# A change to a kernel

A Trainium2 kernel in raw Bass. Each change is traced through the code before it is run; then its result is given, and at the end why.

## The inputs

From the reference program:

~~~python
kernel_name = 'mk_recurrent_d1_jaxref_r8_fd75f4'
~~~

The reference program's inputs, by name, type and shape:

~~~text
L0_attn_hidden: float32 [2, 1024, 128]
L0_attn_norm1_w: float32 [128]
L0_attn_norm2_w: float32 [128]
L0_attn_g_wq: float32 [128, 128]
L0_attn_g_kv_down: float32 [128, 32]
L0_attn_g_k_up: float32 [32, 32]
L0_attn_g_v_up: float32 [32, 32]
L0_attn_g_wo: float32 [128, 128]
L0_attn_l_wq: float32 [128, 128]
L0_attn_l_wk: float32 [128, 32]
L0_attn_l_wv: float32 [128, 32]
L0_attn_l_wo: float32 [128, 128]
L0_ffn_router_weight: float32 [8, 128]
L0_ffn_router_bias: float32 [8]
L0_ffn_gate_up_proj: float32 [8, 512, 128]
L0_ffn_gate_up_proj_bias: float32 [8, 512]
L0_ffn_down_proj: float32 [8, 128, 256]
L0_ffn_down_proj_bias: float32 [8, 128]
~~~

## The kernel

This version passes the check below. Parts that the changes do not touch are left out, as marked.

~~~python
import concourse.bass as bass
from concourse import mybir
from contextlib import ExitStack
B, S, D = 2, 1024, 128
T = S // 128
H, KVH, HD = 16, 4, 8
J = H // KVH
WIN = 32
E, I = 8, 256
TOPK = 4
LIMIT, ALPHA = 7.0, 1.702
LN_EPS, RMS_EPS = 1e-5, 1e-6
HEADS = H + KVH
QK = HEADS * HD
PROJ = QK + KVH * HD
PARTS = 4
QKSCALE = 64.0
EXP_SCALE = 1.0 / (QKSCALE * QKSCALE * HD ** 0.5)
MAGIC = float(0x5F3759DF)
CH = 512
NCH = S // CH
IT = I // 128
WSCALE = 32.0
ACC = WSCALE * WSCALE
HU = NCH * E * IT
UNITS = [(b, t, kt) for b in range(B) for t in range(T) for kt in [t] + list(range(t))]
NU, NG = len(UNITS), len(UNITS) // B
ENDS = {u: UNITS[u][0] * T + UNITS[u][1] for u in range(NU) if u + 1 == NU or UNITS[u + 1][:2] != UNITS[u][:2]}
LAG = 2
TURNS = {}
for end, tile in sorted(ENDS.items()):
    TURNS[max([end + 3] + [step + 2 * LAG for step in TURNS])] = tile
STAGES = [(b, ph) for ph in ("g", "l") for b in range(B)]
HT = T // 2
HH = HT * HEADS
LJ = 5 * T - 1
NL = 5
Q_STEPS = ("stats", "std", "norm", "xT", "project0", "project1", "logits", "rope", "newton1", "newton2",
           "rotate", "split", "kT", "qT0", "qT1")
R_STEPS = ("compare", "max", "rank", "choose", "weigh", "wT0", "wT1")
NW = (4 * E + 2 * E) // 4
NGUW = E
def local_job(t, k):
    return 5 * t + k - (1 if t > 0 else 0)
def schedule():
    def spread(main, side):
        out, at = [], 0
        for i, m in enumerate(main):
            to = (i + 1) * len(side) // len(main)
            out += [m] + side[at:to]
            at = to
        return out
    def Q(qh, first="stats", last="qT1"):
        return [("Q", qh, k) for k in Q_STEPS[Q_STEPS.index(first):Q_STEPS.index(last) + 1]]
    def R(b, first="compare", last="wT1"):
        return [("R", b, k) for k in R_STEPS[R_STEPS.index(first):R_STEPS.index(last) + 1]]
    def G(lo, hi):
        return [("G", u) for u in range(lo, hi)]
    def result(b):
        return [("O", b * NCH + c) for c in range(NCH)]
    steps = []
    weights = [("W", n) for n in range(NW + 1)]
    steps += Q(0, "stats", "xT") + spread(Q(0, "project0"), weights)
    steps += Q(1, "stats", "norm")
    between = [[] for _ in range(NU + 1)]
    def place(at, groups):
        for i, group in enumerate(groups):
            between[at + i] += group
    def one_by_one(items):
        return [[item] for item in items]
    place(0, one_by_one(Q(1, "xT", "project1")) + [Q(1, "logits", "rope"), Q(1, "newton1", "newton2"), Q(1, "rotate", "split"), []]
          + one_by_one(Q(1, "kT")))
    place(5, [Q(2, "stats", "stats"), Q(2, "std", "std"), [], Q(2, "norm", "norm")])
    at = 10
    for qh in range(2, 6):
        if qh == 4:
            place(NG, one_by_one(R(0, "wT0")))
            at = NG + 2
        place(at, one_by_one(Q(qh, "xT", "project1") + (Q(qh, "logits", "logits") if qh < 4 else []) + Q(qh, "rope", "split")) + [[]]
              + one_by_one(Q(qh, "kT")))
        length = 13 if qh < 4 else 12
        if qh < 5:
            place(at + length - 5, one_by_one(Q(qh + 1, "stats", "std")) + [[], Q(qh + 1, "norm", "norm")])
        if qh in (3, 5):
            place(at, one_by_one(R(qh // 4, "compare", "weigh")))
        at += length
    place(at, one_by_one(R(1, "wT0")))
    for u in range(-1, NU):
        steps += [("G", u)] + between[u + 1]
    fills = []
    for n in range(B * HU + 2):
        fills += [("F", n, 0), ("F", n, 1)]
        g, r = divmod(n - 2, E * IT)
        if n >= 2 and r == E * IT - 1:
            fills += [("Y", g, 0), ("Y", g, 1)]
    local = [[("L", t, k) for k in range(NL)] for t in range(B * T + 1)]
    first = spread(sum(local[:T], []), Q(6) + Q(7))
    others = G(NU, max(TURNS) + 2 * LAG + 1) + first + local[T] + result(0) + sum(local[T + 1:], [])
    steps += spread(fills, others)
    steps += result(B - 1)
    return steps
def gated_attention_moe_kernel(nc, hidden, n1, n2, g_wq, g_kvd, g_ku, g_vu, g_wo, l_wq, l_wk, l_wv, l_wo,
                               r_w, r_b, gu_w, gu_b, dn_w, dn_b, c32, c16, out):
    fp32, fp16, i32 = mybir.dt.float32, mybir.dt.float16, mybir.dt.int32
    ALU = mybir.AluOpType
    ACT = mybir.ActivationFunctionType
    AXX = mybir.AxisListType.X
    SCHEDULE = schedule()
    ctx = ExitStack()
    with ctx:
        def sb(name, shape, dt=fp32):
            return ctx.enter_context(nc.sbuf_tensor(name, shape, dt))
        def sem(name):
            return ctx.enter_context(nc.semaphore(name))
        k32 = sb("k32", [128, c32.shape[1]])
        ident = k32[:, 0:128]
# ... lines 117 to 138 left out
        xT = sb("xT", [128, HT * 128])
# ... lines 140 to 146 left out
        qk = sb("qk", [128, HH, HD])
        rot = sb("rot", [128, HH, HD])
        rtmp = sb("rtmp", [128, HH, HD])
        sq = sb("sq", [128, HH, HD])
        msq = sb("msq", [128, HH])
        rn = sb("rn", [128, HH])
        stk = sb("stk", [128, HH, PARTS, HD], fp16)
        qT = sb("qT", [128, B, T, J * 128], fp16)
        kz = sb("kz", [128, B, KVH, S], fp16)
        v = sb("v", [128, B, T, KVH, 32])
        P = sb("P", [128, 3, KVH * 512])
        Pp = sb("Pp", [128, 2, 512])
        oT = sb("oT", [128, 2, 512])
        on = sb("on", [128, 2, 128])
        onT = sb("onT", [128, 2, 128])
        rec = sb("rec", [128, 2, H])
        lg = sb("lg", [128, B, T, E])
        pair_gt = sb("pair_gt", [128, T * E * E])
        pair_eq = sb("pair_eq", [128, T * E * E])
        rank = sb("rank", [128, T * E])
        cw = sb("cw", [128, T, E])
        mx = sb("mx", [128, 2, T])
        wT = sb("wT", [E, B, S])
        wb = sb("wb", [128, E, CH])
        gate = sb("gate", [128, 2, CH])
        sig = sb("sig", [128, 2, CH])
        up = sb("up", [128, 2, CH])
        aw = sb("aw", [128, 2, CH])
        yT = sb("yT", [128, CH])
        ys = sb("ys", [128, T, D])
        staging = P[:, :, :].rearrange("p a b -> p (a b)")
        gu_in = staging[:, 0:4 * E * 128].rearrange("p (m d) -> p m d", d=128)
        dn_in = staging[:, 4 * E * 128:6 * E * 128].rearrange("p (e i) -> p e i", i=I)
        ps = ctx.enter_context(nc.psum_tensor("ps", [128, 4096], fp32))
        def bank(i, n=1):
            return ps[:, i * 512:(i + n) * 512]
        PAIR = [bank(0, 2), bank(4, 2)]
        OB = [bank(2), bank(6)]
        M = bank(3)
        SIDE = bank(7)
        LS, LO = bank(0), bank(2)
        RING = [bank(4), bank(5), bank(6)]
        Y = bank(7)
        def q_banks(qh):
            if qh == 0:
                return [bank(0), bank(1), bank(2), bank(3), bank(0), bank(1), bank(2)]
            return [SIDE if qh < 6 else bank(1)] * 7
        w_dram = nc.dram_tensor("combine_rows", [B, E, S], fp32, kind="Internal").ap()
# ... lines 195 to 206 left out
        s_xn = sem("normed")
        s_xtp = sem("x_transposed")
        s_xts = sem("xT_written")
        s_xh = sem("x_hi_written")
        s_xl = sem("x_lo_written")
        s_prj = sem("projected")
        s_pev = sem("projection_evacuated")
        s_sq = sem("squares_done")
        s_cos = sem("rope_cos_done")
        s_sin = sem("rope_sin_done")
        s_rot = sem("rotated")
        s_spl = sem("parts_split")
        s_stk = sem("parts_stacked")
        s_kt = sem("k_transposed")
        s_kTs = sem("kT_written")
        s_qt = sem("q_transposed")
        s_qTs = sem("qT_written")
        s_lg = sem("logits_done")
        s_lgs = sem("logits_written")
        s_lx = sem("logits_shifted")
        s_le = sem("logits_exp")
# ... lines 228 to 235 left out
        s_pv = sem("pv_done")
# ... lines 237 to 240 left out
        s_o = sem("o_evacuated")
# ... lines 242 to 265 left out
        def _(sp):
            def load_x(b, h):
                sp.dma_start(xs[:, b, h * HT:(h + 1) * HT, :],
                             hidden[b, h * HT * 128:(h + 1) * HT * 128, :].rearrange("(t p) d -> p t d", p=128)).then_inc(s_x[2 * b + h], 16)
# ... lines 270 to 285 left out
            for g in range(B * NCH):
# ... lines 287 to 291 left out
                for half in range(2):
# ... lines 293 to 295 left out
                    sp.dma_start(wb[:, es, :], w_dram[b, es, c * CH:(c + 1) * CH].rearrange("(o e) s -> o e s", o=1)
                                 .to_broadcast([128, E // 2, CH])).then_inc(s_wb[half], 16)
                done = [g - NCH, g - NCH + 1] if c == 0 and g > 0 else [g - 1, g] if g == B * NCH - 1 else []
                for r in done:
                    sp.wait_ge(s_out, r + 1)
                    rb_, rc = divmod(r, NCH)
                    sp.dma_start(out[rb_, rc * CH:(rc + 1) * CH, :].rearrange("(t p) d -> p t d", p=128),
                                 ys[:, rc * CH // 128:(rc + 1) * CH // 128, :]).then_inc(s_st, 16)
            sp.wait_ge(s_st, B * NCH * 16)
        @block.tensor
        def _(pe):
            pe.wait_ge(s_prep, 8 * 16)
            nc.tensor.transpose(SIDE[0:32, 0:128], kvd[:, :], ident).then_inc(s_pw, 1)
            nc.tensor.transpose(SIDE[:, 192:192 + E], rw_in[:, :], ident[0:E, 0:E]).then_inc(s_pw, 1)
            pe.wait_ge(s_pe_, 2)
            nc.tensor.matmul(SIDE[:, 128:192], kvdT[:, :], kvu[:, :], start=True, stop=True).then_inc(s_pw, 1)
            def weights(n):
                if n == 0:
                    pe.wait_ge(s_ffn, 4 * 16)
                    pe.wait_ge(s_pe_, 4)
                    nc.tensor.transpose(SIDE[:, 256:256 + 4 * E], gub_in[:, :], ident[0:4 * E, 0:4 * E]).then_inc(s_pw, 1)
                if n >= NW:
                    return
# ... lines 319 to 327 left out
            def qkv(qh, k):
# ... lines 329 to 331 left out
                if k == "xT":
# ... lines 333 to 342 left out
                    if qh == 6:
                        pe.wait_ge(s_ex, 2 * NU)
                    for i in range(HT):
                        last = nc.tensor.transpose(XT[:, i * 128:(i + 1) * 128], x[:, b, h * HT + i, :], ident)
                    last.then_inc(s_xtp, 1)
                if k in ("project0", "project1"):
                    i = int(k[-1])
                    if i == 0:
                        pe.wait_ge(s_xts, qh + 1)
                        if qh == 0:
                            pe.wait_ge(s_pe_, 4)
# ... lines 354 to 357 left out
                    for j in range(2):
                        last = nc.tensor.matmul((PR0, PR1)[i][:, j * PROJ:(j + 1) * PROJ], xT[:, (2 * i + j) * 128:(2 * i + j + 1) * 128],
                                                wproj[ph][:, :], start=True, stop=True)
                    last.then_inc(s_prj, 1)
                if k == "logits" and ph == "g":
                    pe.wait_ge(s_pev, 2 * qh + 2)
                    for i in range(HT):
                        last = nc.tensor.matmul(LG[:, i * E:(i + 1) * E], xT[:, i * 128:(i + 1) * 128], rwT[:, :],
                                                start=True, stop=True)
                    last.then_inc(s_lg, 1)
                def turn(dst, t, head):
                    return nc.tensor.transpose(dst, stk[:, t * HEADS + head:t * HEADS + head + KVH, :, :].rearrange("p a b d -> p (a b d)"),
                                               k16[:, :])
                if k == "kT":
                    pe.wait_ge(s_stk, qh + 1)
                    if qh == 0:
                        pe.wait_ge(s_att, 7 * 16)
# ... lines 375 to 386 left out
            def router(b, k):
                if k in ("wT0", "wT1"):
                    i = int(k[-1])
                    if i == 0:
                        pe.wait_ge(s_cw, b + 1)
                        pe.wait_ge(s_qTs, 8 + 4 * b)
                    else:
                        pe.wait_ge(s_wts, 2 * b + 1)
                    for j in range(HT):
                        last = nc.tensor.transpose(SIDE[0:E, j * 128:(j + 1) * 128], cw[:, i * HT + j, :], ident)
                    last.then_inc(s_wtp, 1)
            def scores(u, part):
                b, t, kt = UNITS[u]
                if kt == t and t in (0, HT) and part == 0:
                    pe.wait_ge(s_kTs, 2 * b + 1 + t // HT)
                    pe.wait_ge(s_qTs, 2 * (2 * b + 1 + t // HT))
                if u == 0 and part == 1:
                    pe.wait_ge(s_te, NW)
                    pe.wait_ge(s_tl, NGUW)
                if u > 0:
                    pe.wait_ge(s_ex, 2 * u + part - 1)
                for c in (2 * part, 2 * part + 1):
                    last = nc.tensor.matmul(PAIR[part][:, (c % 2) * 512:(c % 2 + 1) * 512], kz[:, b, c, kt * 128:(kt + 1) * 128],
                                            qT[:, b, t, :], start=True, stop=True)
                last.then_inc(s_sc, 1)
            def pv(u):
                b, t, kt = UNITS[u]
                p = b * T + t
                first = kt == t
                if first and p >= 2:
                    pe.wait_ge(s_o, p - 1)
                pe.wait_ge(s_ex, 2 * u + 2)
                if first:
                    pe.wait_ge(s_mk, 2 * p + 2)
                for c in range(KVH):
                    last = nc.tensor.matmul(OB[p % 2][32 * c:32 * c + 32, :], v[:, b, kt, c, :], P[:, u % 3, c * 512:(c + 1) * 512],
                                            start=first, stop=u in ENDS)
                last.then_inc(s_pv, 1)
            def o_transpose(p):
                if p > 0:
                    pe.wait_ge(s_x1, p)
                pe.wait_ge(s_o, p + 1)
                for j in range(J):
                    last = nc.tensor.transpose(M[:, j * 128:(j + 1) * 128], oT[:, p % 2, j * 128:(j + 1) * 128], ident)
                last.then_inc(s_ot, 1)
            def on_transpose(p):
                pe.wait_ge(s_on, p + 1)
                nc.tensor.transpose(M[:, 0:128], on[:, p % 2, :], ident).then_inc(s_ont, 1)
            def project_out(p):
                pe.wait_ge(s_ons, p + 1)
                nc.tensor.matmul(M[:, 128:256], onT[:, p % 2, :], wo["g" if p < B * T else "l"][:, :], start=True, stop=True).then_inc(s_wo, 1)
            def global_step(u):
                if u - 2 * LAG in TURNS:
                    project_out(TURNS[u - 2 * LAG])
                if u + 1 < NU:
                    scores(u + 1, 0)
                if u - LAG in TURNS:
                    on_transpose(TURNS[u - LAG])
                if 0 <= u - 1 < NU:
                    pv(u - 1)
                if u in TURNS:
                    o_transpose(TURNS[u])
                if u + 1 < NU:
                    scores(u + 1, 1)
            def local_scores(lt, k):
                b, t = divmod(lt, T)
                n = b * LJ + local_job(t, k)
                if n == 0:
                    pe.wait_ge(s_ex, 2 * NU)
                else:
                    pe.wait_ge(s_lex, n)
# ... lines 458 to 469 left out
            def local_pv(lt):
                b, t = divmod(lt, T)
                pe.wait_ge(s_o, B * T + lt)
                pe.wait_ge(s_lmk, b * LJ + local_job(t, 4 if t else 3) + 1)
                for c in range(KVH):
                    last = nc.tensor.matmul(LO[32 * c:32 * c + 32, :], v[:, b, t, c, :], P[:, lt % 3, c * 512:(c + 1) * 512],
                                            start=True, stop=t == 0)
                if t > 0:
                    for c in range(KVH):
                        last = nc.tensor.matmul(LO[32 * c:32 * c + 32, :].rearrange("p (j q) -> p j q", q=128)[:, :, 0:WIN],
                                                v[:, b, t - 1, c, :], Pp[:, lt % 2, c * 128:(c + 1) * 128], start=False, stop=True)
                last.then_inc(s_lpv, 1)
            def local_step(lt, k):
                if lt < B * T and (k < 4 or lt % T):
                    local_scores(lt, k)
                if lt > 0:
                    p = B * T + lt - 1
                    if k == 1:
                        local_pv(lt - 1)
                    if k == 2:
                        o_transpose(p)
                    if k == 3:
                        on_transpose(p)
                    if k == 4:
                        project_out(p)
            def ffn(n, part):
                g, r = divmod(n, E * IT)
                e, i = divmod(r, IT)
                b, x0 = g // NCH, (g % NCH) * CH
                def hidden(quarter, m, done):
                    if m >= 3:
                        pe.wait_ge(s_gs if (m - 3) % 2 == 0 else s_us, (m - 3) // 2 + 1)
                    for w, src in ((guh, xh), (guh, xl), (gul, xh)):
                        last = nc.tensor.matmul(RING[m % 3], w[:, 4 * e + quarter, :], src[:, b, x0:x0 + CH],
                                                start=(w, src) == (guh, xh), stop=w is gul)
                    last.then_inc(done, 1)
                if n == 0 and part == 0:
                    pe.wait_ge(s_ex, 2 * NU)
                if n % HU == 0 and n < B * HU and part == 0:
                    pe.wait_ge(s_xl, 2 * b + 2)
                    pe.wait_ge(s_xh, 2 * b + 2)
                if n < B * HU and part == 0:
                    if n == 1:
                        pe.wait_ge(s_o, B * T)
                    hidden(i, 2 * n, s_g)
                if n < B * HU and part == 1:
                    hidden(IT + i, 2 * n + 1, s_u)
                if n >= 2 and part == 1:
                    g, r = divmod(n - 2, E * IT)
                    if r == 0 and g > 0:
                        pe.wait_ge(s_yd, g)
                    if n == 2:
                        pe.wait_ge(s_qTs, 12)
                        pe.wait_ge(s_wts, 4)
                    pe.wait_ge(s_aw, n - 1)
                    nc.tensor.matmul(Y, dnT[:, r, :], aw[:, n % 2, :], start=r == 0, stop=False).then_inc(s_dn, 1)
                    if r == E * IT - 1:
                        c = g % NCH
                        nc.tensor.matmul(Y, dnb[:, :], wT[:, g // NCH, c * CH:(c + 1) * CH], start=False, stop=True).then_inc(s_y, 1)
            def y_back(g, k):
                if k == 1:
                    pe.wait_ge(s_ys, g + 1)
                    for i in range(CH // 128):
                        last = nc.tensor.transpose(Y[:, i * 128:(i + 1) * 128], yT[:, i * 128:(i + 1) * 128], ident)
                    last.then_inc(s_yt, 1)
# ... lines 535 to 539 left out
        def _(act):
            def weights(n):
                if n >= NW:
                    return
                act.wait_ge(s_tp, n + 1)
                if n < NGUW:
                    nc.scalar.activation(guh[:, 4 * n:4 * n + 4, :].rearrange("p a b -> p (a b)"), RING[n % 3], ACT.Copy,
                                         scale=WSCALE).then_inc(s_te, 1)
                else:
                    m = 4 * (n - NGUW)
                    nc.scalar.activation(dnT[:, m:m + 4, :].rearrange("p a b -> p (a b)"), RING[n % 3], ACT.Copy,
                                         scale=0.5).then_inc(s_te, 1)
            def qkv(qh, k):
                q, h = divmod(qh, 2)
                b, ph = STAGES[q]
                banks = q_banks(qh)
                if k == "xT":
                    act.wait_ge(s_xtp, qh + 1)
                    if qh > 0:
                        act.wait_ge(s_prj, 2 * qh)
                        act.wait_ge(s_lg, min(qh, 2 * B))
                        act.wait_ge(s_xl, min(qh, 2 * B))
                    nc.scalar.activation(xT[:, :], banks[0], ACT.Copy).then_inc(s_xts, 1)
                if k == "project0" and ph == "g":
                    act.wait_ge(s_xts, qh + 1)
                    nc.scalar.activation(xh[:, b, h * HT * 128:(h + 1) * HT * 128], xT[:, :], ACT.Copy, scale=WSCALE).then_inc(s_xh, 1)
                if k in ("qT0", "qT1") and qh in (0, 6, 7):
                    i = int(k[-1])
                    act.wait_ge(s_qt, 2 * qh + i + 1)
                    if qh == 6:
                        act.wait_ge(s_pv, NU)
                    t = h * HT + 2 * i
                    nc.scalar.activation(qT[:, b, t:t + 2, :].rearrange("p a b -> p (a b)"), banks[5 + i].bitcast(fp16),
                                         ACT.Copy).then_inc(s_qTs, 1)
            def router(b, k):
                if k == "rank":
                    act.wait_ge(s_lx, b + 1)
                    if b > 0:
                        act.wait_ge(s_wts, 2 * b)
                    nc.scalar.activation(cw[:, :, :], lg[:, b, :, :], ACT.Exp).then_inc(s_le, 1)
            def global_step(u):
                if 0 <= u < NU:
                    for part in range(2):
                        act.wait_ge(s_sc, 2 * u + part + 1)
                        if part == 0 and u >= 3:
                            act.wait_ge(s_pv, u - 2)
                        nc.scalar.activation(P[:, u % 3, part * 1024:(part + 1) * 1024], PAIR[part], ACT.Exp,
                                             scale=EXP_SCALE).then_inc(s_ex, 1)
            def local_step(lt, k):
                if lt < B * T and (k < 4 or lt % T):
                    b, t = divmod(lt, T)
                    if lt == 0 and k == 0:
                        act.wait_ge(s_pv, NU)
                    if lt >= 3 and k == 0:
                        act.wait_ge(s_lpv, lt - 2)
                    act.wait_ge(s_lsc, b * LJ + local_job(t, k) + 1)
                    if k < 4:
                        nc.scalar.activation(P[:, lt % 3, k * 512:(k + 1) * 512], LS, ACT.Exp, scale=EXP_SCALE).then_inc(s_lex, 1)
                    else:
                        nc.scalar.activation(Pp[128 - WIN:128, lt % 2, :], LS[128 - WIN:128, :], ACT.Exp,
                                             scale=EXP_SCALE).then_inc(s_lex, 1)
                if lt > 0 and k == 1:
                    p = B * T + lt - 1
                    act.wait_ge(s_lpv, lt)
                    act.wait_ge(s_ot, p - 1)
                    nc.scalar.activation(oT[:, p % 2, :], LO, ACT.Copy).then_inc(s_o, 1)
            def ffn(n, part):
                e, i = (n // IT) % E, n % IT
                if part == 0 and 1 <= n <= B * HU:
                    m = n - 1
                    act.wait_ge(s_gm, m + 1)
                    nc.scalar.activation(sig[:, m % 2, :], gate[:, m % 2, :], ACT.Tanh, scale=ALPHA / 2).then_inc(s_th, 1)
                if n >= B * HU:
                    return
                if part == 0:
                    act.wait_ge(s_g, n + 1)
                    if n >= 2:
                        act.wait_ge(s_a, n - 1)
                    nc.scalar.activation(gate[:, n % 2, :], RING[(2 * n) % 3], ACT.Identity, scale=1.0 / ACC,
                                         bias=gub[:, e, i:i + 1]).then_inc(s_gs, 1)
                else:
                    act.wait_ge(s_u, n + 1)
                    if n >= 2:
                        act.wait_ge(s_aw, n - 1)
                    nc.scalar.activation(up[:, n % 2, :], RING[(2 * n + 1) % 3], ACT.Identity, scale=1.0 / ACC,
                                         bias=gub[:, e, IT + i:IT + i + 1]).then_inc(s_us, 1)
            def y_back(g, k):
                if k == 0:
                    act.wait_ge(s_y, g + 1)
                    nc.scalar.activation(yT[:, :], Y, ACT.Copy).then_inc(s_ys, 1)
                else:
                    c = g % NCH
                    act.wait_ge(s_yt, g + 1)
                    if c == 0 and g > 0:
                        act.wait_ge(s_st, g * 16)
                    nc.scalar.activation(ys[:, c * CH // 128:(c + 1) * CH // 128, :].rearrange("p t d -> p (t d)"), Y, ACT.Tanh,
                                         scale=0.5).then_inc(s_yth, 1)
# ... lines 637 to 641 left out
        def _(pool):
            linked = [0]
            def link(ins):
                ins.then_inc(s_plink, 1)
                linked[0] += 1
                pool.wait_ge(s_plink, linked[0])
            nc.gpsimd.memset(kz[:, 0, :, :].bitcast(fp32), 0.0).then_inc(s_zero, 1)
            link(nc.gpsimd.memset(v[:, 0, :, :, :], 0.0))
            nc.gpsimd.memset(v[:, 0, :, :, HD:HD + 1], 1.0).then_inc(s_zero, 1)
            nc.gpsimd.memset(kz[:, 1, :, :].bitcast(fp32), 0.0).then_inc(s_zero, 1)
            link(nc.gpsimd.memset(v[:, 1, :, :, :], 0.0))
            nc.gpsimd.memset(v[:, 1, :, :, HD:HD + 1], 1.0).then_inc(s_zero, 1)
            nc.gpsimd.memset(Pp[:, :, :], 0.0).then_inc(s_zero, 1)
            def qkv(qh, k):
                h, ph = qh % 2, STAGES[qh // 2][1]
                if k == "project1":
                    pool.wait_ge(s_pev, 2 * qh + 2)
                    if qh > 0:
                        pool.wait_ge(s_stk, qh)
                    nc.gpsimd.tensor_tensor(sq[:, :, :], qk[:, :, :], qk[:, :, :], ALU.mult).then_inc(s_sq, 1)
                    heads = lambda a: a[:, :, :].rearrange("p (t h) d -> p t h d", t=HT)
                    cos = rope[ph][:, h * HT * HD:(h + 1) * HT * HD].rearrange("p (t o d) -> p t o d", t=HT, o=1) \
                        .to_broadcast([128, HT, HEADS, HD])
                    nc.gpsimd.tensor_tensor(heads(rot), heads(qk), cos, ALU.mult).then_inc(s_cos, 1)
                if k == "rope":
                    pool.wait_ge(s_cos, qh + 1)
                    pool.wait_ge(s_sin, qh + 1)
                    nc.gpsimd.tensor_tensor(rot[:, :, :], rot[:, :, :], rtmp[:, :, :], ALU.add).then_inc(s_rot, 1)
                if k == "split":
                    pool.wait_ge(s_spl, qh + 1)
                    st = stk[:, :, :, :].rearrange("p (t h) w d -> p t h w d", t=HT)
                    for w in range(2):
                        nc.gpsimd.tensor_copy(st[:, :, 0:H, 1 + w, :], st[:, :, 0:H, 3 * w, :])
                        last = nc.gpsimd.tensor_copy(st[:, :, H:HEADS, 1 + w, :], st[:, :, H:HEADS, 3 - 3 * w, :])
                    last.then_inc(s_stk, 1)
            def global_step(u):
                if 0 <= u < NU and UNITS[u][1] == UNITS[u][2]:
                    for part in range(2):
                        pool.wait_ge(s_ex, 2 * u + part + 1)
                        p = P[:, u % 3, part * 1024:(part + 1) * 1024].rearrange("p (h q) -> p h q", q=128)
                        nc.gpsimd.affine_select(out=p, in_=p, compare_op=ALU.is_ge, fill=0.0, base=0,
                                                pattern=[[0, 8], [1, 128]], channel_multiplier=-1).then_inc(s_mk, 1)
            def local_step(lt, k):
                if lt < B * T and (k < 4 or lt % T):
                    b, t = divmod(lt, T)
                    pool.wait_ge(s_lex, b * LJ + local_job(t, k) + 1)
                    if k < 4:
                        p = P[:, lt % 3, k * 512:(k + 1) * 512].rearrange("p (h q) -> p h q", q=128)
                        link(nc.gpsimd.affine_select(out=p, in_=p, compare_op=ALU.is_ge, fill=0.0, base=0,
                                                     pattern=[[0, J], [1, 128]], channel_multiplier=-1))
                        nc.gpsimd.affine_select(out=p, in_=p, compare_op=ALU.is_ge, fill=0.0, base=WIN - 1,
                                                pattern=[[0, J], [-1, 128]], channel_multiplier=1).then_inc(s_lmk, 1)
                    else:
                        p = Pp[:, lt % 2, :].rearrange("p (h q) -> p h q", q=WIN)
                        nc.gpsimd.affine_select(out=p, in_=p, compare_op=ALU.is_ge, fill=0.0, base=WIN - 129,
                                                pattern=[[0, H], [-1, WIN]], channel_multiplier=1).then_inc(s_lmk, 1)
            def ffn(n, part):
                if part == 1 and 1 <= n <= B * HU:
                    m = n - 1
                    g, r = divmod(m, E * IT)
                    e = r // IT
                    if r % (E * IT // 2) == 0:
                        pool.wait_ge(s_wb[2 * r // (E * IT)], 16 * (g + 1))
                    pool.wait_ge(s_a, m + 1)
                    if m >= 2:
                        pool.wait_ge(s_dn, m - 1)
                    nc.gpsimd.tensor_tensor(aw[:, m % 2, :], up[:, m % 2, :], wb[:, e, :], ALU.mult).then_inc(s_aw, 1)
            steps = {"Q": qkv, "G": global_step, "L": local_step, "F": ffn}
            for kind, *args in SCHEDULE:
# ... lines 711 to 713 left out
        def _(dve):
            linked = [0]
            def link(ins):
                ins.then_inc(s_link, 1)
                linked[0] += 1
                dve.wait_ge(s_link, linked[0])
            def rsqrt(y, x, n, newton=(0, 1, 2)):
                t0, t1 = ntmp[:, 0, 0:n], ntmp[:, 1, 0:n]
                if 0 in newton:
                    link(nc.vector.tensor_scalar(y.bitcast(i32), x.bitcast(i32), -0.5, MAGIC, ALU.mult, ALU.add))
                for _ in newton:
                    link(nc.vector.scalar_tensor_tensor(t0, y, -0.5, y, ALU.mult, ALU.mult))
                    link(nc.vector.tensor_tensor(t1, t0, x, ALU.mult))
                    link(nc.vector.scalar_tensor_tensor(y, t1, 1.5, y, ALU.add, ALU.mult))
            def bcast(ap, n):
                m = ap.shape[1]
                return ap.rearrange("p (m o) -> p m o", o=1).to_broadcast([128, m, n])
            flat = lambda a: a[:, :, :].rearrange("p a d -> p (a d)")
            def projection_weights(ph):
                return nc.vector.tensor_scalar(wproj[ph][:, 0:H * HD].rearrange("p (j c d) -> p j c d", j=J, c=KVH),
                                               wq_in[ph][:, :].rearrange("p (c j d) -> p j c d", j=J, c=KVH),
                                               norm_w[ph][:, 0:1], None, ALU.mult)
            def weights(n):
# ... lines 737 to 741 left out
                if 1 <= n <= NGUW:
                    m = n - 1
                    dve.wait_ge(s_te, m + 1)
                    nc.vector.scalar_tensor_tensor(gul[:, 4 * m:4 * m + 4, :].rearrange("p a b -> p (a b)"), RING[m % 3], WSCALE,
                                                   guh[:, 4 * m:4 * m + 4, :].rearrange("p a b -> p (a b)"), ALU.mult,
                                                   ALU.subtract).then_inc(s_tl, 1)
                if n == NW:
                    dve.wait_ge(s_att, 7 * 16)
# ... lines 750 to 752 left out
            def qkv(qh, k):
# ... lines 754 to 776 left out
                if k == "stats" and ph == "l":
                    s4 = xsq[:, :, :]
                    xx = x[:, b, h * HT:(h + 1) * HT, :]
                    dve.wait_ge(s_x1, b * T + (h + 1) * HT)
                    link(nc.vector.tensor_tensor(s4, xx, xx, ALU.mult))
                    link(nc.vector.tensor_reduce(rs[:, 2, :], s4, AXX, ALU.add))
                    link(nc.vector.tensor_scalar(rs[:, 3, :], rs[:, 2, :], 1.0 / D, RMS_EPS, ALU.mult, ALU.add))
                if k == "std" and ph == "l":
                    rsqrt(rs[:, 1, :], rs[:, 3, :], HT)
                if k in ("project0", "project1"):
                    i = int(k[-1])
                    if qh == 0:
                        dve.wait_ge(s_zero, 5)
                    if ph == "l" and h == 0:
                        dve.wait_ge(s_pv, (b + 1) * NG)
                    dve.wait_ge(s_prj, 2 * qh + i + 1)
                    src = banks[1 + i][:, 0:2 * PROJ].rearrange("p (t n) -> p t n", t=2)
                    r = rs[:, 1, 2 * i:2 * i + 2]
                    t = h * HT + 2 * i
                    nc.vector.tensor_tensor(qk[:, 2 * i * HEADS:(2 * i + 2) * HEADS, :].rearrange("p (t a) d -> p t (a d)", t=2),
                                            src[:, :, 0:QK], bcast(r, QK), ALU.mult)
                    nc.vector.tensor_tensor(v[:, b, t:t + 2, :, 0:HD], src[:, :, QK:PROJ].rearrange("p t (c d) -> p t c d", c=KVH),
# ... lines 799 to 817 left out
                if k == "newton2":
                    rsqrt(rn[:, :], msq[:, :], HH, (1, 2))
                if k == "rotate":
                    dve.wait_ge(s_rot, qh + 1)
                    link(nc.vector.tensor_tensor(rot[:, :, :], rot[:, :, :], bcast(rn[:, :], HD), ALU.mult))
                if k == "split":
                    if qh > 0:
                        dve.wait_ge(s_qt, 2 * qh)
                    link(nc.vector.tensor_copy(stk[:, :, 0, :], rot[:, :, :]))
                    nc.vector.tensor_tensor(stk[:, :, 3, :], rot[:, :, :], stk[:, :, 0, :], ALU.subtract).then_inc(s_spl, 1)
                if k == "kT":
                    dve.wait_ge(s_kt, qh + 1)
                    at = h * HT * 128
                    for c in range(KVH):
                        last = nc.vector.tensor_copy(kz[32 * c:32 * c + 32, b, c, at:at + HT * 128],
                                                     banks[4].bitcast(fp16)[32 * c:32 * c + 32, 0:HT * 128])
                    last.then_inc(s_kTs, 1)
                if k in ("qT0", "qT1") and qh in (1, 2, 3, 4, 5):
                    i = int(k[-1])
                    dve.wait_ge(s_qt, 2 * qh + i + 1)
                    t = h * HT + 2 * i
                    nc.vector.tensor_copy(qT[:, b, t:t + 2, :].rearrange("p a b -> p (a b)"), banks[5 + i].bitcast(fp16)).then_inc(s_qTs, 1)
                if ph == "g":
                    if k == "logits":
                        dve.wait_ge(s_lg, qh + 1)
                        rbb = rb[:, :].rearrange("p (o e) -> p o e", o=1).to_broadcast([128, HT, E])
                        nc.vector.tensor_tensor(lg[:, b, h * HT:(h + 1) * HT, :], banks[3][:, 0:HT * E].rearrange("p (t e) -> p t e", e=E),
                                                rbb, ALU.add).then_inc(s_lgs, 1)
                    if k == ("qT1" if qh == 0 else "logits"):
                        dve.wait_ge(s_xh, qh + 1)
                        at = slice(h * HT * 128, (h + 1) * HT * 128)
                        nc.vector.scalar_tensor_tensor(xl[:, b, at], xT[:, :], WSCALE, xh[:, b, at], ALU.mult, ALU.subtract).then_inc(s_xl, 1)
            def router(b, k):
                lgf = lg[:, b, :, :].rearrange("p t e -> p (t e)")
# ... lines 852 to 859 left out
                if k == "max":
                    link(nc.vector.tensor_reduce(mx[:, 0, :], lg[:, b, :, :], AXX, ALU.max))
                    nc.vector.tensor_tensor(lg[:, b, :, :], lg[:, b, :, :], bcast(mx[:, 0, :], E), ALU.subtract).then_inc(s_lx, 1)
                if k == "rank":
                    before = earlier.rearrange("p (o e) -> p o e", o=1).to_broadcast([128, T, E * E])
# ... lines 865 to 880 left out
            def o_normalise(p):
                dve.wait_ge(s_ot, p + 1)
                o = M.rearrange("p (j c d) -> p j c d", j=J, c=KVH)
                link(nc.vector.reciprocal(rec[:, p % 2, :].rearrange("p (j c) -> p j c", j=J), o[:, :, :, HD]))
                nc.vector.tensor_tensor(on[:, p % 2, :].rearrange("p (c j d) -> p j c d", c=KVH, j=J), o[:, :, :, 0:HD],
                                        rec[:, p % 2, :].rearrange("p (j c o) -> p j c o", j=J, o=1).to_broadcast([128, J, KVH, HD]),
                                        ALU.mult).then_inc(s_on, 1)
            def on_evacuate(p):
                dve.wait_ge(s_ont, p + 1)
                nc.vector.tensor_copy(onT[:, p % 2, :], M[:, 0:128]).then_inc(s_ons, 1)
            def residual(p):
                dve.wait_ge(s_wo, p + 1)
                xt = x[:, (p // T) % B, p % T, :]
                nc.vector.tensor_tensor(xt, M[:, 128:256], xt, ALU.add).then_inc(s_x1, 1)
            def global_step(u):
                if u - 2 * LAG in TURNS:
                    residual(TURNS[u - 2 * LAG])
                if u - LAG in TURNS:
                    on_evacuate(TURNS[u - LAG])
                if u in TURNS:
                    o_normalise(TURNS[u])
                if u - 1 in ENDS:
                    p = ENDS[u - 1]
                    dve.wait_ge(s_pv, u)
                    nc.vector.tensor_copy(oT[:, p % 2, :], OB[p % 2]).then_inc(s_o, 1)
            def local_step(lt, k):
                if lt > 0:
                    p = B * T + lt - 1
                    if k == 2:
                        o_normalise(p)
                    if k == 3:
                        on_evacuate(p)
                    if k == 4:
                        residual(p)
            def ffn(n, part):
                if 1 <= n <= B * HU and part == 0:
                    m = n - 1
                    dve.wait_ge(s_us, m + 1)
                    nc.vector.tensor_scalar(up[:, m % 2, :], up[:, m % 2, :], 1.0 + LIMIT, 1.0 - LIMIT, ALU.min, ALU.max)
                    dve.wait_ge(s_th, m + 1)
                    link(nc.vector.scalar_tensor_tensor(sig[:, m % 2, :], sig[:, m % 2, :], 1.0, gate[:, m % 2, :], ALU.add, ALU.mult))
                    nc.vector.tensor_tensor(up[:, m % 2, :], up[:, m % 2, :], sig[:, m % 2, :], ALU.mult).then_inc(s_a, 1)
                if n < B * HU and part == 1:
                    dve.wait_ge(s_gs, n + 1)
                    nc.vector.tensor_scalar(gate[:, n % 2, :], gate[:, n % 2, :], LIMIT, None, ALU.min).then_inc(s_gm, 1)
            def y_back(g, k):
                if k == 1:
                    c = g % NCH
                    dve.wait_ge(s_yth, g + 1)
                    y = ys[:, c * CH // 128:(c + 1) * CH // 128, :].rearrange("p t d -> p (t d)")
                    nc.vector.scalar_tensor_tensor(y, y, 1.0, Y, ALU.add, ALU.mult).then_inc(s_yd, 1)
            def result(g):
                b, c = divmod(g, NCH)
                ts = slice(c * CH // 128, (c + 1) * CH // 128)
                part = lambda a: a.rearrange("p t d -> p (t d)")
                y = part(ys[:, ts, :])
                dve.wait_ge(s_x1, (B + b) * T + (c + 1) * CH // 128)
                dve.wait_ge(s_yd, g + 1)
                link(nc.vector.scalar_tensor_tensor(y, y, 0.5, part(x[:, b, ts, :]), ALU.mult, ALU.mult))
                nc.vector.tensor_tensor(y, y, part(xs[:, b, ts, :]), ALU.add).then_inc(s_out, 1)
# ... lines 941 to 950 left out
_INS = ["L0_attn_hidden", "L0_attn_norm1_w", "L0_attn_norm2_w", "L0_attn_g_wq", "L0_attn_g_kv_down", "L0_attn_g_k_up",
# ... lines 952 to 954 left out
def _constants():
    import numpy as np
    f = np.float32
    parts = [np.eye(128, dtype=f), np.tile(np.tril(np.ones((E, E), f), -1).reshape(1, -1), (128, 1))]
    for base in (1000000.0, 10000.0):
        inv = (f(1.0) / f(base) ** (np.arange(0, HD, 2, dtype=f) / f(HD))).astype(f)
        ang = np.arange(S, dtype=f)[:, None] * inv[None, :]
        cos, sin = np.cos(ang), np.sin(ang)
        for a in (np.stack([cos, cos], -1), np.stack([-sin, sin], -1)):
            parts.append(a.reshape(T, 128, HD).transpose(1, 0, 2).reshape(128, T * HD).astype(f))
    return np.ascontiguousarray(np.concatenate(parts, 1)), np.eye(128, dtype=np.float16)
def kernel(**inputs):
# ... lines 967 to 973 left out
    for name, a in [(n, _np.ascontiguousarray(inputs[n])) for n in _INS] + [("const32", c32), ("const16", c16)]:
        arrays[f"in_{name}_dram"] = a
        args.append(nc.dram_tensor(f"in_{name}_dram", a.shape, _mybir.dt.from_np(a.dtype), kind="ExternalInput").ap())
    args.append(nc.dram_tensor("out_0_dram", (B, S, D), _mybir.dt.float32, kind="ExternalOutput").ap())
# ... lines 978 to 981 left out
~~~

## The check

Each version is built for the chip and then run in the instruction-level simulator with its race detector on. The run must end, and the outputs must be finite and agree with the reference within bounds. A version can fail by a data race, a semaphore race, a deadlock, NaN or inf, wrong values, a read of memory that it has not written, or a refusal by the build. The simulator fills memory that was never written with NaN and refuses most reads of bytes that still belong to an earlier tile. The race detector takes semaphore waits and drains, with what follows from them, as order. Queue order serves between TensorE's matmuls and transposes, except in the row-tile case below; on another engine it does not order a compute instruction's write after an earlier compute instruction's read, whatever the distance. It also counts as data races, when nothing orders them, two engines on one PSUM bank and 32-partition quadrant, reads included; two matmuls from different row tiles of one tiling mode into one bank and quadrant; and two Pool instructions in which different Q7 cores both read or both write the same 16 partitions, the cores being counted from each operand's start partition. A wait on an engine's compute instruction covers its earlier compute instructions. Most reads of SBUF or PSUM bytes last written under another tensor's name are refused, padding included.

## Change 1, to the kernel above

~~~diff
--- before.py
+++ after.py
@@ -29,8 +29,9 @@
 LAG = 2
 TURNS = {}
 for end, tile in sorted(ENDS.items()):
-    TURNS[max([end + 3] + [step + 2 * LAG for step in TURNS])] = tile
+    TURNS[max([end + 4] + [step + 2 * LAG for step in TURNS])] = tile
 STAGES = [(b, ph) for ph in ("g", "l") for b in range(B)]
+BETWEEN = range(1, 6)
 HT = T // 2
 HH = HT * HEADS
 LJ = 5 * T - 1
@@ -154,9 +155,9 @@
         qT = sb("qT", [128, B, T, J * 128], fp16)
         kz = sb("kz", [128, B, KVH, S], fp16)
         v = sb("v", [128, B, T, KVH, 32])
-        P = sb("P", [128, 3, KVH * 512])
+        P = sb("P", [128, 4, KVH * 512])
         Pp = sb("Pp", [128, 2, 512])
-        oT = sb("oT", [128, 2, 512])
+        oT = sb("oT", [128, 3, 512])
         on = sb("on", [128, 2, 128])
         onT = sb("onT", [128, 2, 128])
         rec = sb("rec", [128, 2, H])
@@ -168,8 +169,8 @@
         mx = sb("mx", [128, 2, T])
         wT = sb("wT", [E, B, S])
         wb = sb("wb", [128, E, CH])
-        gate = sb("gate", [128, 2, CH])
-        sig = sb("sig", [128, 2, CH])
+        gate = P[:, 3, 0:2 * CH].rearrange("p (a b) -> p a b", a=2)
+        sig = P[:, 3, 2 * CH:4 * CH].rearrange("p (a b) -> p a b", a=2)
         up = sb("up", [128, 2, CH])
         aw = sb("aw", [128, 2, CH])
         yT = sb("yT", [128, CH])
@@ -215,7 +216,6 @@
         s_cos = sem("rope_cos_done")
         s_sin = sem("rope_sin_done")
         s_rot = sem("rotated")
-        s_spl = sem("parts_split")
         s_stk = sem("parts_stacked")
         s_kt = sem("k_transposed")
         s_kTs = sem("kT_written")
@@ -419,7 +419,7 @@
                 if first:
                     pe.wait_ge(s_mk, 2 * p + 2)
                 for c in range(KVH):
-                    last = nc.tensor.matmul(OB[p % 2][32 * c:32 * c + 32, :], v[:, b, kt, c, :], P[:, u % 3, c * 512:(c + 1) * 512],
+                    last = nc.tensor.matmul(OB[p % 2][32 * c:32 * c + 32, :], v[:, b, kt, c, :], P[:, u % 4, c * 512:(c + 1) * 512],
                                             start=first, stop=u in ENDS)
                 last.then_inc(s_pv, 1)
             def o_transpose(p):
@@ -427,7 +427,7 @@
                     pe.wait_ge(s_x1, p)
                 pe.wait_ge(s_o, p + 1)
                 for j in range(J):
-                    last = nc.tensor.transpose(M[:, j * 128:(j + 1) * 128], oT[:, p % 2, j * 128:(j + 1) * 128], ident)
+                    last = nc.tensor.transpose(M[:, j * 128:(j + 1) * 128], oT[:, p % 3, j * 128:(j + 1) * 128], ident)
                 last.then_inc(s_ot, 1)
             def on_transpose(p):
                 pe.wait_ge(s_on, p + 1)
@@ -442,8 +442,8 @@
                     scores(u + 1, 0)
                 if u - LAG in TURNS:
                     on_transpose(TURNS[u - LAG])
-                if 0 <= u - 1 < NU:
-                    pv(u - 1)
+                if 0 <= u - 2 < NU:
+                    pv(u - 2)
                 if u in TURNS:
                     o_transpose(TURNS[u])
                 if u + 1 < NU:
@@ -554,6 +554,8 @@
                 b, ph = STAGES[q]
                 banks = q_banks(qh)
                 if k == "xT":
+                    if qh in BETWEEN:
+                        return
                     act.wait_ge(s_xtp, qh + 1)
                     if qh > 0:
                         act.wait_ge(s_prj, 2 * qh)
@@ -563,7 +565,7 @@
                 if k == "project0" and ph == "g":
                     act.wait_ge(s_xts, qh + 1)
                     nc.scalar.activation(xh[:, b, h * HT * 128:(h + 1) * HT * 128], xT[:, :], ACT.Copy, scale=WSCALE).then_inc(s_xh, 1)
-                if k in ("qT0", "qT1") and qh in (0, 6, 7):
+                if k in ("qT0", "qT1") and qh not in BETWEEN:
                     i = int(k[-1])
                     act.wait_ge(s_qt, 2 * qh + i + 1)
                     if qh == 6:
@@ -581,9 +583,9 @@
                 if 0 <= u < NU:
                     for part in range(2):
                         act.wait_ge(s_sc, 2 * u + part + 1)
-                        if part == 0 and u >= 3:
-                            act.wait_ge(s_pv, u - 2)
-                        nc.scalar.activation(P[:, u % 3, part * 1024:(part + 1) * 1024], PAIR[part], ACT.Exp,
+                        if part == 0 and u >= 4:
+                            act.wait_ge(s_pv, u - 3)
+                        nc.scalar.activation(P[:, u % 4, part * 1024:(part + 1) * 1024], PAIR[part], ACT.Exp,
                                              scale=EXP_SCALE).then_inc(s_ex, 1)
             def local_step(lt, k):
                 if lt < B * T and (k < 4 or lt % T):
@@ -602,7 +604,7 @@
                     p = B * T + lt - 1
                     act.wait_ge(s_lpv, lt)
                     act.wait_ge(s_ot, p - 1)
-                    nc.scalar.activation(oT[:, p % 2, :], LO, ACT.Copy).then_inc(s_o, 1)
+                    nc.scalar.activation(oT[:, p % 3, :], LO, ACT.Copy).then_inc(s_o, 1)
             def ffn(n, part):
                 e, i = (n // IT) % E, n % IT
                 if part == 0 and 1 <= n <= B * HU:
@@ -613,6 +615,8 @@
                     return
                 if part == 0:
                     act.wait_ge(s_g, n + 1)
+                    if n == 0:
+                        act.wait_ge(s_pv, NU)
                     if n >= 2:
                         act.wait_ge(s_a, n - 1)
                     nc.scalar.activation(gate[:, n % 2, :], RING[(2 * n) % 3], ACT.Identity, scale=1.0 / ACC,
@@ -667,18 +671,11 @@
                     pool.wait_ge(s_cos, qh + 1)
                     pool.wait_ge(s_sin, qh + 1)
                     nc.gpsimd.tensor_tensor(rot[:, :, :], rot[:, :, :], rtmp[:, :, :], ALU.add).then_inc(s_rot, 1)
-                if k == "split":
-                    pool.wait_ge(s_spl, qh + 1)
-                    st = stk[:, :, :, :].rearrange("p (t h) w d -> p t h w d", t=HT)
-                    for w in range(2):
-                        nc.gpsimd.tensor_copy(st[:, :, 0:H, 1 + w, :], st[:, :, 0:H, 3 * w, :])
-                        last = nc.gpsimd.tensor_copy(st[:, :, H:HEADS, 1 + w, :], st[:, :, H:HEADS, 3 - 3 * w, :])
-                    last.then_inc(s_stk, 1)
             def global_step(u):
                 if 0 <= u < NU and UNITS[u][1] == UNITS[u][2]:
                     for part in range(2):
                         pool.wait_ge(s_ex, 2 * u + part + 1)
-                        p = P[:, u % 3, part * 1024:(part + 1) * 1024].rearrange("p (h q) -> p h q", q=128)
+                        p = P[:, u % 4, part * 1024:(part + 1) * 1024].rearrange("p (h q) -> p h q", q=128)
                         nc.gpsimd.affine_select(out=p, in_=p, compare_op=ALU.is_ge, fill=0.0, base=0,
                                                 pattern=[[0, 8], [1, 128]], channel_multiplier=-1).then_inc(s_mk, 1)
             def local_step(lt, k):
@@ -783,6 +780,12 @@
                     link(nc.vector.tensor_scalar(rs[:, 3, :], rs[:, 2, :], 1.0 / D, RMS_EPS, ALU.mult, ALU.add))
                 if k == "std" and ph == "l":
                     rsqrt(rs[:, 1, :], rs[:, 3, :], HT)
+                if k == "xT" and qh in BETWEEN:
+                    dve.wait_ge(s_xtp, qh + 1)
+                    dve.wait_ge(s_prj, 2 * qh)
+                    dve.wait_ge(s_lg, min(qh, 2 * B))
+                    dve.wait_ge(s_xh, min(qh, 2 * B))
+                    nc.vector.tensor_copy(xT[:, :], banks[0]).then_inc(s_xts, 1)
                 if k in ("project0", "project1"):
                     i = int(k[-1])
                     if qh == 0:
@@ -824,7 +827,12 @@
                     if qh > 0:
                         dve.wait_ge(s_qt, 2 * qh)
                     link(nc.vector.tensor_copy(stk[:, :, 0, :], rot[:, :, :]))
-                    nc.vector.tensor_tensor(stk[:, :, 3, :], rot[:, :, :], stk[:, :, 0, :], ALU.subtract).then_inc(s_spl, 1)
+                    link(nc.vector.tensor_tensor(stk[:, :, 3, :], rot[:, :, :], stk[:, :, 0, :], ALU.subtract))
+                    st = stk[:, :, :, :].rearrange("p (t h) w d -> p t h w d", t=HT)
+                    for w in range(2):
+                        nc.vector.tensor_copy(st[:, :, 0:H, 1 + w, :], st[:, :, 0:H, 3 * w, :])
+                        last = nc.vector.tensor_copy(st[:, :, H:HEADS, 1 + w, :], st[:, :, H:HEADS, 3 - 3 * w, :])
+                    last.then_inc(s_stk, 1)
                 if k == "kT":
                     dve.wait_ge(s_kt, qh + 1)
                     at = h * HT * 128
@@ -832,7 +840,7 @@
                         last = nc.vector.tensor_copy(kz[32 * c:32 * c + 32, b, c, at:at + HT * 128],
                                                      banks[4].bitcast(fp16)[32 * c:32 * c + 32, 0:HT * 128])
                     last.then_inc(s_kTs, 1)
-                if k in ("qT0", "qT1") and qh in (1, 2, 3, 4, 5):
+                if k in ("qT0", "qT1") and qh in BETWEEN:
                     i = int(k[-1])
                     dve.wait_ge(s_qt, 2 * qh + i + 1)
                     t = h * HT + 2 * i
@@ -899,10 +907,10 @@
                     on_evacuate(TURNS[u - LAG])
                 if u in TURNS:
                     o_normalise(TURNS[u])
-                if u - 1 in ENDS:
-                    p = ENDS[u - 1]
-                    dve.wait_ge(s_pv, u)
-                    nc.vector.tensor_copy(oT[:, p % 2, :], OB[p % 2]).then_inc(s_o, 1)
+                if u - 2 in ENDS:
+                    p = ENDS[u - 2]
+                    dve.wait_ge(s_pv, u - 1)
+                    nc.vector.tensor_copy(oT[:, p % 3, :], OB[p % 2]).then_inc(s_o, 1)
             def local_step(lt, k):
                 if lt > 0:
                     p = B * T + lt - 1
~~~

### Trace

1. The diff, in order.
- `TURNS` starts at `end + 4`; `BETWEEN = range(1, 6)` is new.
- `P` grows from 3 to 4 slots, `oT` from 2 to 3.
- `gate` and `sig` become views of `P[:, 3, ...]`.
- `s_spl` goes.
- PE: `pv` reads `P[:, u % 4]`, `o_transpose` reads `oT[:, p % 3]`, and `global_step` issues `pv(u - 2)` instead of `pv(u - 1)`.
- ACT: `xT` is skipped for qh 1..5; the `qT` condition names the same qh 0, 6, 7; Exp waits `s_pv >= u - 3` from u = 4; the local `oT` slot is `p % 3`; `ffn` at n == 0 waits `s_pv >= NU`.
- Pool: the split copies go; the global mask uses `u % 4`.
- DVE: evacuates `xT` for qh 1..5, makes the split copies itself, and evacuates OB at `u - 2 in ENDS`.

2. Space and views. `P` adds 8192 bytes per partition, `gate` and `sig` return 4096 each, and `oT` adds 2048. Net growth is 2 KiB. `staging` is now 8192 elements wide and uses 0:6144, that is slots 0 to 2 only. Views of `P` keep the name `P`. Local steps use `lt % 3`, so they never touch slot 3.

3. P slots. u = 4 writes slot 0, last read by pv(0); the wait is `s_pv >= 1`. u = 3 is the first write of slot 3 and has no earlier reader. u = 71 writes slot 3, last read by pv(67), with a wait of 68. ACT in G(u) needs pv(u-4), issued at PE's G(u-2), so no cycle arises. `scores(u + 1, 1)` waits `s_ex >= 2u + 2`, which ACT's G(u) supplies. Ordered.

4. TURNS. The ends are 0, 2, 5, 9, 14, 20, 27, 35, 36, 38, 41, 45, 50, 56, 63, 71. With `end + 4` and spacing 4, the keys become 4, 8, 12, 16, 20, 24, 31, 39, 43, 47, 51, 55, 59, 63, 67, 75. Hence `G(NU, max(TURNS) + 2 * LAG + 1)` is G(72)..G(79), eight steps. Each `residual` falls at turn + 4, at or before the next `o_transpose`, and both engines run their project/residual part first in the step. That closes.

5. oT slots. DVE writes `oT[p % 3]` at end + 2, and the last reader is `o_transpose(p - 3)`, which `o_normalise(p - 3)` has awaited through `s_ot`. p = 3: written at G(11), turn of 0 at G(4). p = 10: written at G(43), turn of 7 at G(39). p = 15: written at G(73), turn of 12 at G(59). For local p = 16, ACT waits `s_ot >= 15`, which covers the transpose of 13. Ordered.

6. OB banks. pv of the first unit of p waits `s_o >= p - 1`. For p = 2 (u = 3) the pv is in G(5) and evacuation of tile 0 is in G(2). For p = 15 the first unit is u = 64, pv in G(66), and evacuation of 13 (end 56) is in G(58). No cycle inside the G sequence.

7. DVE xT copy. It waits `s_xtp`, `s_prj` and `s_lg`, and for ACT's read of `xT` it waits `s_xh`. DVE's own earlier read of `xT` is the `xl` instruction; the queue does not order a write after it. For qh 2, linked instructions of qh 1's `newton1`/`newton2` and `rotate` come between, and a linked wait covers earlier DVE instructions. For qh 1 the `norm` part between is left out. The engine may read PSUM and write fp32 SBUF. Q4's `project0` waits `s_pv >= 36`; it follows G(38), and pv(35) is issued in G(37). That holds too.

8. Split on DVE. Parts 0 and 3 are both linked before the copies read them, and the four copies write disjoint regions. `s_stk` on the last covers the earlier ones, so PE and Pool's `s_stk` wait keep their meaning. The `s_spl` wait vanished with its only reader.

9. The hand-over to the FFN. Does the later `pv` still precede everything that waits for it? `HU` = 2 * 8 * 2 = 32, so fills hold 66 * 2 = 132 F entries plus 8 Y entries, 140. Others hold 8 (G) + 70 (40 local steps plus 30 Q) + 5 + 2 + 40 = 125. `spread` uses `to = (i + 1) * 125 // 140`, which gives 0, 1, 2, 3 for i = 0..3. The order is F(0,0); F(0,1), G(72); F(1,0), G(73); F(1,1), G(74).

10. PE over that order, with `0 <= u - 2 < NU: pv(u - 2)`.
- F(0,0) issues `hidden` m = 0 and F(0,1) issues m = 1, neither with a ring wait.
- G(72) issues pv(70), no longer pv(71).
- F(1,0) meets `if n == 1: pe.wait_ge(s_o, B * T)`, so `s_o >= 16`.
- pv(71) is in G(73), behind that wait in PE's own queue.

11. Can `s_o` reach 16 otherwise? Global increments are one per tile; tile 14 (end 63) comes at G(65) and makes 15. The sixteenth belongs to tile 15, at DVE's G(73), after `dve.wait_ge(s_pv, u - 1)` = 72. `s_pv` reaches 72 only on pv(71). The other incrementer is ACT's local step, which waits `s_lpv >= 1`, and `local_pv` lies later on PE and itself waits `s_o >= 16`. Nothing fills the count.

12. The other engines at that point. ACT at F(0,0) has `act.wait_ge(s_pv, NU)` = 72 before the first gate, so it stops as well, without giving `s_gs`. DVE at F(0,1) waits `s_gs >= 1` and stops before G(72) and G(73). The new ACT wait closes a second loop: DVE needs ACT, ACT needs pv(71), pv(71) stands behind PE's wait for DVE. In the version before, pv(71) and its evacuation stood in G(72), ahead of F(1,0), so the same PE wait was met.

13. Could the left-out lines change this? The PE dispatch lines are not printed, but the `for kind, *args in SCHEDULE` loop shown on Pool walks the list in order, and the PE functions take the same step arguments. The waits and the delayed pv are all printed.

14. Weighing. Slot reuse in `P` and `oT`, the aliasing of `gate`, and the split on DVE all close by printed waits. The one fault is certain on every schedule: PE waits in F(1,0) for an evacuation whose pv it issues only in G(73). The forecast is a hang after the last global unit, with `s_pv` at 71 and `s_o` at 15.

Verdict before the run: it deadlocks (chance of passing: 3 in 100).

### Result

The version deadlocked.

~~~text
DeadlockException: Deadlock detected!
simulate(): machine quiescent with 59 timeline(s) still parked — deadlock:
  core 0 I-1417: parked on SemWait { wait: SyncWait { sync_type: semaphore, id: 149, ant_name: Some("o_evacuated"), wait_mode: sem_ge_imm, wait_value: Some(16), wait_reg: None }, receive_overhead_ns: 29 }
  core 0 I-3086: parked on SemWait { wait: SyncWait { sync_type: semaphore, id: 144, ant_name: Some("pv_done"), wait_mode: sem_ge_imm, wait_value: Some(72), wait_reg: None }, receive_overhead_ns: 8 }
~~~

## Trying a fix

Steps 9 to 12 found it: I-1417 is PE's `s_o` wait for 16; I-3086, waiting for 72 on `pv_done`, fits ACT's `s_pv >= NU`. The message is short of naming engines. The repair must put pv(71) and its evacuation, G(73), before F(1,0); the schedule does so for every engine.

~~~diff
--- before.py
+++ after.py
@@ -97,6 +97,6 @@
     local = [[("L", t, k) for k in range(NL)] for t in range(B * T + 1)]
     first = spread(sum(local[:T], []), Q(6) + Q(7))
-    others = G(NU, max(TURNS) + 2 * LAG + 1) + first + local[T] + result(0) + sum(local[T + 1:], [])
-    steps += spread(fills, others)
+    others = G(NU + 2, max(TURNS) + 2 * LAG + 1) + first + local[T] + result(0) + sum(local[T + 1:], [])
+    steps += G(NU, NU + 2) + spread(fills, others)
     steps += result(B - 1)
     return steps
~~~

PE issues pv(70) and pv(71), and DVE evacuates tile 15, before any fill, so both parked counts arrive. The spread now mixes 123 entries into 140: the last entry of `result(0)` follows fill 95, after Y of group 1 (fill 72) and before group 2's `s_st` wait near fill 106. The remaining risk is a race that the hang hid; it looks small. Chance of passing: 88 in 100.

The patched version passed the check.

The run confirms that pv(71) and the evacuation of tile 15, placed before every fill, clear the hang, and that the counts after it hold; the patched version was not run on a chip. The patch cures the fault and keeps the whole change. It gives up G(72) and G(73) interleaved with the first fills. By the printed waits, F(0,0) and F(0,1) could stay ahead, with both steps placed before F(1,0).

## Why change 1 failed

The rule comes from the code: each compute engine walks `SCHEDULE` in order, so a wait cannot be met by work that stands later in the same stream. In the original kernel the last pv and its evacuation stood in G(72), ahead of F(1,0). On a chip it would hang as well: unsatisfiable waits are a cause that the Trainium skill's "Debugging Trainium Hangs" lists.

The trace in hindsight. The forecast was right. Steps 9 to 11 decided it, and step 12 found the ACT wait that the message also shows.

Step 13 rests on the left-out PE dispatch lines, and the result bears it out. Step 7 left open whether the unprinted `norm` lines order the qh 1 write of `xT` after the `xl` read. The patched version keeps those lines and passed.

To carry over. When a software pipeline delays a stage by one step, recompute which schedule entry now holds its last trip, and check that no engine that produces that trip's result first meets, in its own stream, a wait that needs the result, directly or through another engine, above all where the tail is interleaved with the next phase. Another engine may meet such a wait early if the producers do not depend on what it does later.
